# A change to a kernel

A Trainium2 kernel in Tile for eight cores. Each change is traced through the code before it is run; then its result is given, and at the end why.

## The reference

~~~python
import numpy as np
import jax
import jax.numpy as jnp
def _softmax(x, axis=-1):
    return jax.nn.softmax(x, axis=axis)
def _gelu(x):
    return jax.nn.gelu(x, approximate=True)
def _silu(x):
    return jax.nn.silu(x)
def _sigmoid(x):
    return jax.nn.sigmoid(x)
def _layernorm(x, axis=-1, eps=1e-05):
    m = jnp.mean(x, axis=axis, keepdims=True)
    v = jnp.var(x, axis=axis, keepdims=True)
    return (x - m) / jnp.sqrt(v + eps)
def _scatter_add(tgt, idx, src, axis=0):
    return tgt.at[idx].add(src)
def _segment_sum(src, seg, n):
    return jax.ops.segment_sum(src, seg, n)
kernel_name = 'mk_macaron_d1_jaxref_r8_cf4d0b'
def setup_float32(seed: int=0):
    np.random.seed(seed)
    _w = jnp.asarray
    def _L0_attn_setup():
        import jax, jax.numpy as jnp
        import numpy as np
        B, L, D_MODEL = (2, 256, 128)
        NH, FD = (16, 16)
        HD = D_MODEL // NH
        EPS = 1e-12
        def taylor_exp(x):
            d = x.shape[-1]
            rd = np.sqrt(float(d))
            rrd = np.sqrt(rd)
            r2 = np.sqrt(2.0)
            x2 = (x[..., :, None] * x[..., None, :]).reshape(x.shape[:-1] + (d * d,)) / (rd * r2)
            ones = jnp.ones(x.shape[:-1] + (1,), dtype=x.dtype)
            return jnp.concatenate([ones, x / rrd, x2], axis=-1)
        key = jax.random.key(0)
        ks = jax.random.split(key, 5)
        x = jax.random.normal(ks[0], (B, L, D_MODEL), dtype=jnp.float32)
        s = 0.02
        Wq = jax.random.normal(ks[1], (D_MODEL, NH * FD), dtype=jnp.float32) * s
        Wk = jax.random.normal(ks[2], (D_MODEL, NH * FD), dtype=jnp.float32) * s
        Wv = jax.random.normal(ks[3], (D_MODEL, NH * HD), dtype=jnp.float32) * s
        Wo = jax.random.normal(ks[4], (NH * HD, D_MODEL), dtype=jnp.float32) * s
        return {'x': x, 'Wq': Wq, 'Wk': Wk, 'Wv': Wv, 'Wo': Wo}
    _L0_attn_in = _L0_attn_setup()
    def _L0_ffn_setup():
        import jax, jax.numpy as jnp
        import numpy as np
        B, S, D, H = (8, 128, 128, 512)
        E, R = (3, 8)
        SCALING = 1.0 / R
        def _mole(x, W, b, A, Bm, Rw):
            gates = jax.nn.softmax(jnp.einsum('bsd,de->bse', x, Rw), axis=-1)
            base = jnp.einsum('bsd,dh->bsh', x, W) + b
            z = jnp.einsum('bsd,edr->ebsr', x, A)
            zg = z * jnp.transpose(gates, (2, 0, 1))[..., None]
            lora = jnp.einsum('ebsr,erh->bsh', zg, Bm)
            return base + SCALING * lora
        key = jax.random.key(0)
        ks = jax.random.split(key, 12)
        s = lambda k, shape, scale: jax.random.normal(k, shape, dtype=jnp.float32) * scale
        return {'x': s(ks[0], (B, S, D), 1.0), 'W1': s(ks[1], (D, H), D ** (-0.5)), 'b1': jnp.zeros((H,), jnp.float32), 'A1': s(ks[2], (E, D, R), D ** (-0.5)), 'B1': s(ks[3], (E, R, H), 0.0) + s(ks[4], (E, R, H), R ** (-0.5)), 'R1': s(ks[5], (D, E), D ** (-0.5)), 'W2': s(ks[6], (H, D), H ** (-0.5)), 'b2': jnp.zeros((D,), jnp.float32), 'A2': s(ks[7], (E, H, R), H ** (-0.5)), 'B2': s(ks[8], (E, R, D), R ** (-0.5)), 'R2': s(ks[9], (H, E), H ** (-0.5))}
    _L0_ffn_in = _L0_ffn_setup()
    _d = {'L0_attn_x': _L0_attn_in['x'], 'L0_attn_Wq': _L0_attn_in['Wq'], 'L0_attn_Wk': _L0_attn_in['Wk'], 'L0_attn_Wv': _L0_attn_in['Wv'], 'L0_attn_Wo': _L0_attn_in['Wo'], 'L0_ffn_W1': _L0_ffn_in['W1'], 'L0_ffn_b1': _L0_ffn_in['b1'], 'L0_ffn_A1': _L0_ffn_in['A1'], 'L0_ffn_B1': _L0_ffn_in['B1'], 'L0_ffn_R1': _L0_ffn_in['R1'], 'L0_ffn_W2': _L0_ffn_in['W2'], 'L0_ffn_b2': _L0_ffn_in['b2'], 'L0_ffn_A2': _L0_ffn_in['A2'], 'L0_ffn_B2': _L0_ffn_in['B2'], 'L0_ffn_R2': _L0_ffn_in['R2']}
    _x0 = _d['L0_attn_x']
    _d['L0_attn_x'] = jax.random.normal(jax.random.fold_in(jax.random.key(0), 1), (32, 256, 128), dtype=_x0.dtype)
    del _x0
    return _d
def reference_float32(L0_attn_x, L0_attn_Wq, L0_attn_Wk, L0_attn_Wv, L0_attn_Wo, L0_ffn_W1, L0_ffn_b1, L0_ffn_A1, L0_ffn_B1, L0_ffn_R1, L0_ffn_W2, L0_ffn_b2, L0_ffn_A2, L0_ffn_B2, L0_ffn_R2):
    def _L0_attn_ref(x, Wq, Wk, Wv, Wo):
        import jax, jax.numpy as jnp
        import numpy as np
        B, L, D_MODEL = (2, 256, 128)
        NH, FD = (16, 16)
        HD = D_MODEL // NH
        EPS = 1e-12
        def taylor_exp(x):
            d = x.shape[-1]
            rd = np.sqrt(float(d))
            rrd = np.sqrt(rd)
            r2 = np.sqrt(2.0)
            x2 = (x[..., :, None] * x[..., None, :]).reshape(x.shape[:-1] + (d * d,)) / (rd * r2)
            ones = jnp.ones(x.shape[:-1] + (1,), dtype=x.dtype)
            return jnp.concatenate([ones, x / rrd, x2], axis=-1)
        b, l, _ = x.shape
        q = (x @ Wq).reshape(b, l, NH, FD).transpose(0, 2, 1, 3)
        k = (x @ Wk).reshape(b, l, NH, FD).transpose(0, 2, 1, 3)
        v = (x @ Wv).reshape(b, l, NH, HD).transpose(0, 2, 1, 3)
        qf = taylor_exp(q)
        kf = taylor_exp(k)
        A = jnp.einsum('bhnd,bhmd->bhnm', qf, kf)
        A = jnp.tril(A)
        y = jnp.einsum('bhnm,bhme->bhne', A, v)
        z = 1.0 / (jnp.einsum('bhld,bhld->bhl', qf, jnp.cumsum(kf, axis=2)) + EPS)
        y = y * z[..., None]
        y = y.transpose(0, 2, 1, 3).reshape(b, l, NH * HD)
        return y @ Wo
    def _L0_ffn_ref(x, W1, b1, A1, B1, R1, W2, b2, A2, B2, R2):
        import jax, jax.numpy as jnp
        import numpy as np
        B, S, D, H = (8, 128, 128, 512)
        E, R = (3, 8)
        SCALING = 1.0 / R
        def _mole(x, W, b, A, Bm, Rw):
            gates = jax.nn.softmax(jnp.einsum('bsd,de->bse', x, Rw), axis=-1)
            base = jnp.einsum('bsd,dh->bsh', x, W) + b
            z = jnp.einsum('bsd,edr->ebsr', x, A)
            zg = z * jnp.transpose(gates, (2, 0, 1))[..., None]
            lora = jnp.einsum('ebsr,erh->bsh', zg, Bm)
            return base + SCALING * lora
        h = _mole(x, W1, b1, A1, B1, R1)
        h = jax.nn.relu(h)
        return _mole(h, W2, b2, A2, B2, R2)
    x = L0_attn_x
    x = x + 0.5 * _L0_ffn_ref(_layernorm(x, axis=-1), L0_ffn_W1, L0_ffn_b1, L0_ffn_A1, L0_ffn_B1, L0_ffn_R1, L0_ffn_W2, L0_ffn_b2, L0_ffn_A2, L0_ffn_B2, L0_ffn_R2)
    x = x + _L0_attn_ref(_layernorm(x, axis=-1), L0_attn_Wq, L0_attn_Wk, L0_attn_Wv, L0_attn_Wo)
    x = x + 0.5 * _L0_ffn_ref(_layernorm(x, axis=-1), L0_ffn_W1, L0_ffn_b1, L0_ffn_A1, L0_ffn_B1, L0_ffn_R1, L0_ffn_W2, L0_ffn_b2, L0_ffn_A2, L0_ffn_B2, L0_ffn_R2)
    return x
_drawn_inputs = setup_float32
def setup_float32(seed=0):
    import zlib
    import numpy as np
    out = dict(_drawn_inputs(seed))
    spreads = {'L0_ffn_b1': (0.0, 0.1), 'L0_ffn_b2': (0.0, 0.1)}
    factors = {'L0_attn_Wq': 8.0,
     'L0_attn_Wk': 8.0,
     'L0_attn_Wv': 4.787,
     'L0_attn_Wo': 5.316,
     'L0_ffn_R2': 3.334}
    for name, (base, spread) in spreads.items():
        noise = np.random.default_rng([zlib.crc32(name.encode()), seed]).standard_normal(out[name].shape)
        drawn = base * np.exp(spread * noise) if base else spread * noise
        out[name] = jnp.asarray(drawn.astype(out[name].dtype))
    for name, factor in factors.items():
        out[name] = (out[name] * factor).astype(out[name].dtype)
    return out
def setup_inputs():
    return {k: jnp.asarray(v).astype(jnp.bfloat16) for k, v in setup_float32(0).items()}
def reference(**inputs):
    out = reference_float32(**{k: v.astype(jnp.float32) for k, v in inputs.items()})
    return jax.tree.map(lambda v: v.astype(jnp.bfloat16), out)
~~~

## The kernel

This version passes the check below.

~~~python
from contextlib import ExitStack
import concourse.bass as bass
from concourse import mybir
from concourse.libnrt import (
    PhysicalAddress,
    get_dma_mask_from_physical,
    logical_to_physical_core_id,
)
ACT = mybir.ActivationFunctionType
ALU = mybir.AluOpType
AX = mybir.AxisListType
F32 = mybir.dt.float32
BF16 = mybir.dt.bfloat16
NB = 4
EPS_LN = 1e-5
EPS_Z = 1e-12
def input_shard_spec():
    return {"L0_attn_x": (("core_a", "core_b", "hbm"), None, None)}
ORDER = """
0G 2D w w w w w w w w w w w w w w w 33P3 27D 28D 5G 4D 29D 34D 30G w w w w w 9P4 1D 31G 10A 11D w w
w 35P3 36D w 191P4 37D 12P5 186D 38G 192A 185D 32G 8G 39A 187D w 193P4 13A 40D 348P6 41D 42D 23G
194D 188A 43D 195D 343D w w w 44P3 46P0 189A 342D 45A 49P5 196D 349D 197A 47P 344D 190A 198D 50P
199D 345A 200D 22G 48D 204P3 51A 350P1 207P6 201G 3G 351D 52P4 346A 202P2 26D 53P 347A 24G 352D
203A 54D 353D 25G 55D 205P 354A 56D 208P 355D 356D 57A 206A 64P2 58D 59D 65P 60D 357D 209A 61D 358G
500D w w 62P3 210P1 499D 505P5 63D 211P 359P4 501D 506A 66P 212D 20P3 502G 360A 213D 67D w 14P5 21A
214G 68D 7G 503G 361P3 215A 15A 69D 17A 362P 216D 19A 70D 222P2 218D 217D 507P0 71D 364P6 219G 508D
72A 18D 504G 509D 6G 220P1 16D 365P 73A 510D 221A 223P 75D 511A 74D 366A 224P 512D 513D 76P1 514D
518P5 225D 515G 77A 521P0 226D 363A 516P6 227D 78P1 517D 83P2 228D 79A 80D 81P4 84A 522P 229D 82D
367P3 230G 85P1 523A 519P 231G 368P 86D 87P44 520A 105P20 114P65 369D 370D 123P0 88A 115D 371G 233G
99P1c 120P57 102P0d 372A 106A 232G 96P4b 116N 374D 100A 373D 234P6 379P3 375D 103D 121A 376G 111P2f
93P1e 235A 122G 377P5 380P 97A 104N 378D 238P6 107D 89G 524P0 94A 381P 239D 236P4 101G 112A 525P
133P 98G 240P5 383D 129P 237A 135P 526D 113G 382D 128P 90P61 108P15 385D 117P26 241A 384D 95G 527D
132P 118A 130P 386D 127P 528G 109D 124P 387G 242P5 126P 529A 91A 119G 271P20 250P44 253P3f 243A
110N 531D 131P 388G 530D 272D 251A 134P 265P1d 256P67 262P09 254A 92G 274P58 277P42 389G 273N 532D
257A 390D 125P 533G 536P2 275A 258D 534P3 537P 263A 535D 391P6 266A 538P 392D 259P5b 268P33 136A
540D 278A 247P1c 542D 137A 539D 279G 393P4 248A 252D 541D 395P6 138D 255G 269A 397P2 260D 396A 270G
399P0 280P0 394A 249G 261N 276D 139P3 398A 267G 244P5e 410P61 404P15 407P46 140D 264D 400A 543D
291P 245A 405D 284P 544G 285P 287P 283P 545G 408A 292P 289P 282P 416P38 401P0f 411A 406N 246D
419P4a 546G 413P17 434P59 547G 417D 402A 428P63 420A 548P2 286P 290P 418N 412D 281P 549A 288P 421G
414D 141P3 435A 554P4 403G 429A 409G 552P2 415N 293D 142D 555A 550P0 430G 294D 553A 425P14 422P32
431P5d 295D 436G 551D 556P6 426A 437P0 557D 432A 296P4 427G 441P 143D 149P1 144D 423A 297D 570P0e
576P50 433G 145D 150A 424D 558P31 567P6b 561P4c 146G 571A 577D 147G 446P 151P2 568A 298P1 439P 444P
440P 562A 578N 152D 447P 299D 569G 445P 449P 443P 153D 559A 448P 148G 301D 442P 154G 438P 563D
564P49 585P14 591P5a 155A 582P05 450A 560G 157D 588P68 156D 579P37 300D 451A 573P22 572G 586A 452D
592D 589A 594P0 587G 306P1 580A 453P6 590G 601P 593N 307D 565A 599P 596P 302D 162P5 158D 581G 583D
454A 604P 566G 595P 303A 598P 574A 308P4 455P1 165P3 584N 159D 304A 309D 575G 160P0 310D 605P 456D
602P 311G 606P 161A 597P 600P 457D 312A 603P 305A 463P2 458D 163P 607A 313D 314D 459D 608A 315D
166P 464A 316G 609D 460A 465P2 164A 317P0 610P4 466D 319P1 467D 461A 611D 318A 322P5 468D 612P6
469A 320P 167A 470D 613D 168P4 323P 321A 471D 169P 472D 614D 620P2 473G 479P6 462A 170D 615D 324A
171D 474P0 621D 476P3 172G 475D 325P1 616D 326P 173A 622P0 477P 617A 327D 623D 480P 174D 175D 618A
624D 633P2 478A 176D 328D 625G 481D 180P5 329G 626A 177G 181P 330A 619A 627D 178P4 628D 482P6 629D
483P 331D 179A 636P3 630D 333D 484D 631P0 332D 182P 485D 337P4 334G 632D 183D 486G 634P 184D 487A
335P1 637P 635A 656G 336D 338P 489D 488D 339P 638A 490D 639P2 494P0 491G 340D 341D 640P 651P5 657G
641D 492P3 652P 642D 493A 495P 643D 644A 496P 645D 646D 647D 498D 648G 497D w w w w w w w w w w w
649P6 658G 650A 653P 654D 655D 659G
"""
class Slot:
    def __init__(self, tag):
        self.tag, self.idx = tag, 0
class Node:
    def __init__(self, num, cost, deps, emit, get, rel, tie, t0, need):
        self.num, self.cost, self.deps, self.emit = num, cost, deps, emit
        self.get, self.rel, self.tie, self.t0, self.need = get, rel, tie, t0, need
class Graph:
    def __init__(self):
        self.nodes = []
    def add(self, cost, deps, emit, get=(), rel=(), tie=None, t0=0.0, need=None):
        deps = [d if isinstance(d, tuple) else (d, 0.0) for d in deps if d is not None]
        node = Node(len(self.nodes), cost, deps, emit, get, rel, tie, t0, need)
        self.nodes.append(node)
        return node
    def issue(self, order, filler):
        names = {"P": "PE", "A": "ACT", "D": "DVE", "G": "POOL", "S": "SP", "N": "NONE"}
        for token in order.split():
            if token == "w":
                filler()
                continue
            cut = next(k for k, c in enumerate(token) if c in names)
            node = self.nodes[int(token[:cut])]
            for slot, c in zip(node.get, token[cut + 1 :]):
                slot.idx = int(c, 16)
            node.emit(names[token[cut]])
def kernel(tc, ins, outs):
    nc = tc.nc
    out = outs[0]
    x_in = ins["L0_attn_x"]
    with ExitStack() as st:
        st.enter_context(tc.manual_schedule())
        cst = st.enter_context(tc.tile_pool(name="cst", bufs=1))
        per = st.enter_context(tc.tile_pool(name="per", bufs=1))
        ps = st.enter_context(tc.tile_pool(name="ps", bufs=1, space=bass.MemoryType.PSUM))
        bank = [ps.tile([128, 512], F32, name=f"bank{k}") for k in range(7)]
        bankY = ps.tile([128, 512], F32, name="bankY")
        bufA = [cst.tile([128, 512], BF16, name=f"A{k}") for k in range(16)]
        def psum(slot, dt=F32):
            v = bank[slot.idx][:]
            return v if dt == F32 else v.bitcast(BF16)
        graph = Graph()
        add = graph.add
        xb = [cst.tile([128, 2, 128], BF16, name=f"xb{b}") for b in range(NB)]
        def load_x(b):
            nc.sync.dma_start(out=xb[b][:], in_=x_in[b].rearrange("(p j) d -> p j d", j=2))
        raw1 = cst.tile([128, 27], BF16, name="raw1")
        raww1 = cst.tile([128, 512], BF16, name="raww1")
        rawqk = cst.tile([128, 512], BF16, name="rawqk")
        rawv = cst.tile([128, 128], BF16, name="rawv")
        ra1 = cst.tile([128, 27], BF16, name="ra1")
        w1 = cst.tile([128, 512], BF16, name="w1")
        ra2 = cst.tile([128, 4, 27], BF16, name="ra2")
        w2 = cst.tile([128, 4, 128], BF16, name="w2")
        wq = cst.tile([128, 2, 2, 128], BF16, name="wq")
        wk = cst.tile([128, 2, 128], BF16, name="wk")
        wv = cst.tile([128, 128], BF16, name="wv")
        wo = cst.tile([128, 128], BF16, name="wo")
        b1z = cst.tile([128, 2, 512], BF16, name="b1z")
        b2z = cst.tile([128, 2, 128], BF16, name="b2z")
        load_x(0)
        nc.scalar.dma_start(out=raw1[:, 0:3], in_=ins["L0_ffn_R1"][:, :])
        nc.sync.dma_start(
            out=raw1[:, 3:27].rearrange("d (e r) -> d e r", e=3),
            in_=ins["L0_ffn_A1"][:, :, :].rearrange("e d r -> d e r"),
        )
        nc.scalar.dma_start(out=raww1[:], in_=ins["L0_ffn_W1"][:, :])
        nc.scalar.preload_act_table_set("natural_log_exp_and_others")
        load_x(1)
        still = cst.tile([128, 128], BF16, name="still")
        nc.vector.memset(still[:], 0.0)
        epsl = cst.tile([128, 1], F32, name="epsl")
        nc.vector.memset(epsl[:], EPS_LN)
        idn = cst.tile([128, 128], BF16, name="idn")
        nc.gpsimd.memset(idn[:], 1.0)
        nc.gpsimd.affine_select(idn[:], idn[:], pattern=[[1, 128]], compare_op=ALU.is_equal, fill=0.0, base=0, channel_multiplier=-1)
        nc.vector.memset(b1z[:], 0.0)
        nc.vector.memset(b2z[:], 0.0)
        nc.sync.dma_start(out=b1z[0:24, 0, :], in_=ins["L0_ffn_B1"][:, :, :].rearrange("e r h -> (e r) h"))
        nc.sync.dma_start(out=b1z[24:25, 0, :], in_=ins["L0_ffn_b1"][:].rearrange("(o h) -> o h", o=1))
        load_x(2)
        nc.sync.dma_start(out=ra2[:, :, 0:3], in_=ins["L0_ffn_R2"][:, :].rearrange("(c p) e -> p c e", p=128))
        for e in range(3):
            nc.sync.dma_start(
                out=ra2[:, :, 3 + 8 * e : 11 + 8 * e],
                in_=ins["L0_ffn_A2"][e].rearrange("(c p) r -> p c r", p=128),
            )
        nc.sync.dma_start(out=w2[:], in_=ins["L0_ffn_W2"][:, :].rearrange("(c p) d -> p c d", p=128))
        nc.sync.dma_start(out=b2z[0:24, 0, :], in_=ins["L0_ffn_B2"][:, :, :].rearrange("e r h -> (e r) h"))
        nc.sync.dma_start(out=b2z[24:25, 0, :], in_=ins["L0_ffn_b2"][:].rearrange("(o h) -> o h", o=1))
        nc.sync.dma_start(out=rawqk[:, 0:256], in_=ins["L0_attn_Wq"][:, :])
        nc.sync.dma_start(out=rawqk[:, 256:512], in_=ins["L0_attn_Wk"][:, :])
        nc.sync.dma_start(out=rawv[:], in_=ins["L0_attn_Wv"][:, :])
        load_x(3)
        nc.sync.dma_start(out=wo[:], in_=ins["L0_attn_Wo"][:, :])
        NZ = 2 * NB
        zgs = cst.tile([128, NZ, 128], BF16, name="zgs")
        nc.vector.memset(zgs[:, 0:2, :], 0.0)
        mhalf = cst.tile([128, 2], F32, name="mhalf")
        nc.vector.memset(mhalf[:], -0.5)
        eps2 = cst.tile([128, 1], F32, name="eps2")
        nc.vector.memset(eps2[:], 2.0 * EPS_Z)
        cmat = cst.tile([128, 128], BF16, name="cmat")
        nc.vector.tensor_scalar(cmat[:], idn[:], -1.0 / 128.0, None, ALU.add)
        tri = cst.tile([128, 256], BF16, name="tri")
        triq = cst.tile([128, 256], BF16, name="triq")
        vaug = [cst.tile([128, 2, 16, 9], BF16, name=f"vaug{k}") for k in range(NB)]
        def mm(o, lhsT, rhs, start, stop):
            nc.tensor.matmul(o, lhsT=lhsT, rhs=rhs, start=start, stop=stop, skip_group_check=True)
        def filler():
            mm(bankY[:, 384:512], still[:], still[:], True, True)
        def veng(e):
            return nc.vector if e == "DVE" else nc.gpsimd
        def set_const(t, v, n):
            return add({"DVE": 10 + 0.53 * n, "POOL": 20 + 0.86 * n}, [], lambda e: veng(e).memset(t, v))
        def make_tri(e):
            nc.gpsimd.memset(tri[:], 1.0)
            nc.gpsimd.affine_select(tri[:], tri[:], pattern=[[1, 256]], compare_op=ALU.is_ge, fill=0.0, base=0, channel_multiplier=-1)
        n_tri = add({"POOL": 585}, [], make_tri)
        n_triq = add(
            {"DVE": 140, "POOL": 380}, [n_tri], lambda e: veng(e).tensor_scalar(triq[:], tri[:], 0.25, None, ALU.mult)
        )
        n_zgs = [None, set_const(zgs[:, 2:4, :], 0.0, 256), set_const(zgs[:, 4:NZ, :], 0.0, 512)]
        n_va = [set_const(vaug[b][:, :, :, 8:9], 1.0, 32) for b in range(NB)]
        n_wq0 = set_const(wq[:], 0.0, 512)
        def evac(dst, src, n, slot, deps, scale=None):
            def emit(e):
                if scale is not None:
                    if e == "ACT":
                        nc.scalar.activation(dst, src(psum(slot)), ACT.Copy, scale=scale)
                    else:
                        nc.vector.tensor_scalar(dst, src(psum(slot)), scale, None, ALU.mult)
                elif e == "ACT":
                    nc.scalar.copy(dst, src(psum(slot)))
                else:
                    nc.vector.tensor_copy(dst, src(psum(slot)))
            return add({"ACT": 60 + 0.83 * n, "DVE": 70 + 1.04 * n}, deps, emit, rel=[slot])
        def center(n, src, t0, parts):
            p = Slot("P")
            pe = add({"PE": (n, 1)}, [], lambda e: mm(psum(p)[:, 0:n], cmat[:], src, True, True), get=[p], t0=t0)
            def part(dst, a, b, scale):
                return evac(dst, lambda v: v[:, a:b], b - a, p, [pe], scale=scale)
            return [part(*q) for q in parts]
        n_ra1 = center(27, raw1[:], 2900, [(ra1[:, 0:3], 0, 3, 1.0), (ra1[:, 3:27], 3, 27, 0.125)])
        n_w1 = center(512, raww1[:], 3600, [(w1[:], 0, 512, 1.0)])
        pqk = Slot("P")
        n = add({"PE": (512, 1)}, [], lambda e: mm(psum(pqk), cmat[:], rawqk[:], True, True), get=[pqk], t0=8200)
        def parity(v, k):
            return v.rearrange("p (g e f) -> p g e f", e=2, f=16)[:, :, k, :]
        n_wq = [
            evac(parity(wq[:, hf, k, :], k), (lambda hf, k: lambda v: parity(v[:, 128 * hf : 128 * hf + 128], k))(hf, k), 64, pqk, [n, n_wq0])
            for hf in range(2)
            for k in range(2)
        ]
        n_wk = evac(wk[:].rearrange("p a b -> p (a b)"), lambda v: v[:, 256:512], 256, pqk, [n])
        n_wv = center(128, rawv[:], 8600, [(wv[:], 0, 128, 1.0)])
        n_ra2 = add(
            {"DVE": 94, "POOL": 412},
            [],
            lambda e: veng(e).tensor_scalar(ra2[:, :, 3:27], ra2[:, :, 3:27], 0.125, None, ALU.mult),
            t0=6300,
        )
        def spread(w, n, t0, scale):
            return add(
                {"DVE": 70 + 0.26 * n, "POOL": 150 + 0.9 * n},
                [],
                lambda e: veng(e).tensor_scalar(w[32:57, 1, :], w[0:25, 0, :], scale, None, ALU.mult),
                t0=t0,
            )
        def halve(v, n, t0, deps):
            return add(
                {"DVE": 70 + 0.26 * n, "POOL": 150 + 0.9 * n}, deps, lambda e: veng(e).tensor_scalar(v, v, 0.5, None, ALU.mult), t0=t0
            )
        n_b1z = spread(b1z, 512, 4200, 1.0)
        n_b2z = halve(b2z[0:25, 0, :], 128, 7300, [spread(b2z, 128, 7300, 0.5)])
        n_w2 = halve(w2[:], 512, 7200, [])
        def stats(key, src, deps, rs, t0, std=None, zeroed=None):
            stt = per.tile([128, 2, 6], F32, name=f"stt{key}")
            mv = per.tile([128, 2, 2], F32, name=f"mv{key}")
            ln = per.tile([128, 2], F32, name=f"ln{key}")
            def bn(t):
                return add({"DVE": 202}, [deps[t]], lambda e: nc.vector.bn_stats(stt[:, t, :], src[:, t, :]), t0=t0)
            def aggr(e):
                for t in range(2):
                    nc.vector.bn_aggr(mv[:, t, :], stt[:, t, :])
            a = add({"DVE": 150}, [bn(0), bn(1)], aggr)
            def first(e):
                if e == "ACT":
                    nc.scalar.activation(ln[:], mv[:, :, 1], ACT.Ln, bias=epsl[:], scale=1.0)
                else:
                    nc.gpsimd.tensor_scalar(ln[:], mv[:, :, 1], EPS_LN, None, ALU.add)
            def second(e):
                if e == "ACT":
                    nc.scalar.activation(rs[:], ln[:], ACT.Exp, scale=-0.5)
                else:
                    nc.gpsimd.tensor_tensor(rs[:], ln[:], mhalf[:], ALU.pow)
            def third(e):
                if e == "ACT":
                    nc.scalar.activation(std, ln[:], ACT.Exp, scale=0.5)
                else:
                    nc.gpsimd.tensor_tensor(std, ln[:], rs[:], ALU.mult)
            n1 = add({"ACT": 188, "POOL": 177}, [a], first)
            n2 = add({"ACT": 95, "POOL": 664}, [n1], second, tie=n1)
            if std is None:
                return n2
            n3 = add({"ACT": 95, "POOL": 146}, [n2, zeroed], third, tie=n1)
            return n2, n3
        def transposed(key, deps, *src, t0=0.0):
            n = 128 * len(src)
            p = Slot("P")
            o = per.tile([128, n], BF16, name=f"tr{key}")
            def emit(e):
                tp = psum(p, BF16)
                for k, v in enumerate(src):
                    nc.tensor.transpose(tp[:, 128 * k : 128 * k + 128], v, idn[:])
            def copy(e):
                tp = psum(p, BF16)[:, 0:n]
                if e == "ACT":
                    nc.scalar.copy(o[:], tp)
                else:
                    nc.vector.tensor_copy(o[:], tp)
            pe = add({"PE": (n, len(src))}, deps, emit, get=[p], t0=t0)
            return o, add({"DVE": 67 + 0.52 * n, "ACT": 52 + 0.83 * n}, [pe], copy, rel=[p])
        def gates(key, p, deps, n_rs, rs, zg, before):
            mx = per.tile([128, 2], F32, name=f"mx{key}")
            ee = per.tile([128, 2, 3], F32, name=f"ee{key}")
            sm = per.tile([128, 2], F32, name=f"sm{key}")
            rc = per.tile([128, 2], F32, name=f"rc{key}")
            ze = per.tile([128, 2, 24], F32, name=f"ze{key}")
            def g():
                return psum(p)[:, 0:64].rearrange("p (t c) -> p t c", c=32)
            def wide(v, n=3):
                return v[:].unsqueeze(2).to_broadcast([128, 2, n])
            def weigh(e):
                nc.vector.tensor_tensor(
                    ze[:].rearrange("p t (e r) -> p t e r", e=3),
                    g()[:, :, 3:27].rearrange("p t (e r) -> p t e r", e=3),
                    ee[:].unsqueeze(3).to_broadcast([128, 2, 3, 8]),
                    ALU.mult,
                )
            zg2 = zg.rearrange("p (t c) -> p t c", c=32)[:, 0:2, 0:24]
            n1 = add({"DVE": 71}, deps, lambda e: nc.vector.reduce_max(mx[:], g()[:, :, 0:3], axis=AX.X))
            n2 = add({"DVE": 75}, [n1], lambda e: nc.vector.tensor_tensor(ee[:], g()[:, :, 0:3], wide(mx), ALU.subtract))
            n3 = add({"DVE": 75, "POOL": 155}, [n2, n_rs], lambda e: veng(e).tensor_tensor(ee[:], ee[:], wide(rs), ALU.mult))
            n4 = add({"ACT": 98}, [n3], lambda e: nc.scalar.activation(ee[:], ee[:], ACT.Exp))
            n5 = add({"DVE": 75}, [n4], lambda e: nc.vector.reduce_sum(sm[:], ee[:], axis=AX.X))
            n6 = add({"DVE": 119}, [n4], weigh, rel=[p])
            n7 = add({"DVE": 81}, [n5], lambda e: nc.vector.reciprocal(rc[:], sm[:]))
            return add(
                {"DVE": 119, "POOL": 222},
                [n6, n7, before],
                lambda e: veng(e).tensor_tensor(zg2, ze[:], wide(rc, 24), ALU.mult),
            )
        def ffn(key, n, src, deps, dst, t0=0.0):
            rs = per.tile([128, 2], F32, name=f"rs{key}")
            zg = zgs[:, n]
            zeroed = n_zgs[0 if n < 2 else 1 if n < 4 else 2]
            stdcol = zg.rearrange("p (t c) -> p t c", c=32)[:, 0:2, 24]
            n_rs, n_std = stats(key, src, deps, rs, t0, stdcol, zeroed)
            xT, n_xT = transposed(key, deps, src[:, 0, :], src[:, 1, :], t0=t0)
            def pick(e):
                g = psum(pg)[:, 0:64].rearrange("p (t c) -> p t c", c=32)
                for t in range(2):
                    mm(g[:, t, 0:27], xT[:, 128 * t : 128 * t + 128], ra1[:], True, True)
            pg = Slot("P")
            n_g = add({"PE": (54, 2)}, [n_xT] + n_ra1, pick, get=[pg])
            n_zg = gates(key + "a", pg, [n_g], n_rs, rs, zg, zeroed)
            zt, n_zt = transposed(key + "z", [n_zg, n_std], zg)
            h = per.tile([128, 4, 256], BF16, name=f"h{key}")
            def half(c2):
                p = Slot("P")
                def base(e):
                    for k in range(2):
                        c = 2 * c2 + k
                        mm(psum(p)[:, 256 * k : 256 * k + 256], w1[:, 128 * c : 128 * c + 128], xT[:], k == 0, False)
                def lora(e):
                    for k in range(2):
                        c = 2 * c2 + k
                        for t in range(2):
                            o = psum(p)[:, 256 * k + 128 * t : 256 * k + 128 * t + 128]
                            mm(o, b1z[:, t, 128 * c : 128 * c + 128], zt[:], False, k == 1 and t == 1)
                def relu(e):
                    o = h[:, 2 * c2 : 2 * c2 + 2, :].rearrange("p a b -> p (a b)")
                    if e == "ACT":
                        nc.scalar.activation(o, psum(p), ACT.Relu)
                    else:
                        nc.vector.tensor_scalar(o, psum(p), 0.0, None, ALU.max)
                n1 = add({"PE": (512, 2)}, [n_xT] + n_w1, base, get=[p])
                n2 = add({"PE": (512, 4)}, [n1, n_zt, n_b1z], lora)
                return add({"ACT": 478, "DVE": 598}, [n2], relu, rel=[p])
            n_h = [half(0), half(1)]
            pg2, po = Slot("P"), Slot("P")
            def pick2(c2):
                def emit(e):
                    g = psum(pg2)[:, 0:64].rearrange("p (t c) -> p t c", c=32)
                    for c in (2 * c2, 2 * c2 + 1):
                        for t in range(2):
                            mm(g[:, t, 0:27], h[:, c, 128 * t : 128 * t + 128], ra2[:, c, :], c == 0 and t == 0, c == 3)
                return emit
            def down(c2):
                def emit(e):
                    for c in (2 * c2, 2 * c2 + 1):
                        for t in range(2):
                            mm(psum(po)[:, 128 * t : 128 * t + 128], h[:, c, 128 * t : 128 * t + 128], w2[:, c, :], c == 0 and t == 0, False)
                return emit
            n_g = add({"PE": (108, 4)}, [n_h[0], n_ra2], pick2(0), get=[pg2])
            n_g = add({"PE": (108, 4)}, [n_g, n_h[1]], pick2(1))
            n_zg = gates(key + "b", pg2, [n_g], n_rs, rs, zg, n_zt)
            zt2, n_zt2 = transposed(key + "y", [n_zg], zg)
            n_o = add({"PE": (512, 4)}, [n_h[0], n_w2], down(0), get=[po])
            n_o = add({"PE": (512, 4)}, [n_o, n_h[1]], down(1))
            def lora2(e):
                for t in range(2):
                    mm(psum(po)[:, 128 * t : 128 * t + 128], zt2[:], b2z[:, t, :], False, t == 1)
            n_o = add({"PE": (256, 2)}, [n_o, n_zt2, n_b2z], lora2)
            def close(t):
                def emit(e):
                    nc.vector.scalar_tensor_tensor(
                        dst[:, t, :], psum(po)[:, 128 * t : 128 * t + 128], rs[:, t : t + 1], src[:, t, :], ALU.mult, ALU.add
                    )
                return add({"DVE": 263}, [n_o, n_rs], emit, rel=[po])
            return [close(0), close(1)]
        TILES = [(0, 0, g) for g in range(4)] + [(0, 1, g) for g in range(4)] + [(1, 0, g) for g in range(4)]
        def project(b, src, deps):
            key = f"A{b}"
            rs = per.tile([128, 2], F32, name=f"rs{key}")
            n_rs = stats(key, src, deps, rs, 0.0)
            dg = per.tile([128, 2, 128], BF16, name=f"dg{key}")
            def diag(t):
                def emit(e):
                    if e == "DVE":
                        nc.vector.tensor_scalar(dg[:, t, :], idn[:], rs[:, t : t + 1], None, ALU.mult)
                    else:
                        nc.gpsimd.tensor_scalar(dg[:, t, :], idn[:], rs[:, t : t + 1], 0.0, ALU.mult, ALU.add)
                return add({"DVE": 163, "POOL": 340}, [n_rs], emit)
            p, pk, pv = Slot("P"), Slot("P"), Slot("P")
            def turn(e):
                for t in range(2):
                    mm(psum(p)[:, 128 * t : 128 * t + 128], src[:, t, :], dg[:, t, :], True, True)
            n = add({"PE": (256, 2)}, [diag(0), diag(1)], turn, get=[p])
            xT = per.tile([128, 256], BF16, name=f"xT{key}")
            n_x = evac(
                xT[:].rearrange("d (p j) -> d j p", j=2),
                lambda v: v[:, 0:256].rearrange("d (j p) -> d j p", j=2),
                256,
                p,
                [n],
            )
            z = per.tile([128, 2, 2, 256], BF16, name=f"z{key}")
            kT = per.tile([128, 2, 256], BF16, name=f"kT{key}")
            def queries(hf):
                pq = Slot("P")
                def emit(e):
                    for k in range(2):
                        mm(psum(pq)[:, 256 * k : 256 * k + 256], wq[:, hf, k, :], xT[:], True, True)
                n = add({"PE": (512, 2)}, [n_x] + n_wq, emit, get=[pq])
                return evac(z[:, hf].rearrange("p a b -> p (a b)"), lambda v: v[:, 0:512], 512, pq, [n])
            def keys(e):
                for hf in range(2):
                    mm(psum(pk)[:, 256 * hf : 256 * hf + 256], wk[:, hf, :], xT[:], True, True)
            n = add({"PE": (512, 2)}, [n_x, n_wk], keys, get=[pk])
            if b == 0:
                n_k = [evac(kT[:, hf, :], (lambda hf: lambda v: v[:, 256 * hf : 256 * hf + 256])(hf), 256, pk, [n]) for hf in range(2)]
            else:
                n_k = [evac(kT[:].rearrange("p a b -> p (a b)"), lambda v: v[:, 0:512], 512, pk, [n])] * 2
            n_z = [queries(0), queries(1)]
            def values(e):
                for kb in range(2):
                    mm(psum(pv)[:, 128 * kb : 128 * kb + 128], xT[:, 128 * kb : 128 * kb + 128], wv[:], True, True)
            n = add({"PE": (256, 2)}, [n_x] + n_wv, values, get=[pv])
            n_v = evac(
                vaug[b][:, :, :, 0:8].rearrange("p k h e -> p (k h) e"),
                lambda v: v[:, 0:256].rearrange("p (kh e) -> p kh e", e=8),
                256,
                pv,
                [n, n_va[b]],
            )
            return kT, z, n_k, n_z, n_v
        def attend(b, kT, z, n_k, n_z, n_v, x1b, deps, x2b):
            key = f"Y{b}"
            va = vaug[b]
            vf = va[:].rearrange("p k h e -> p k (h e)")
            y = bankY[:, 0:288].rearrange("p (t c) -> p t c", c=144)
            sy = Slot("Y")
            def ones_part(e):
                mm(y[:, 0, :], tri[:, 0:128], vf[:, 0, :], True, False)
                mm(y[:, 1, :], tri[:, 128:256], vf[:, 0, :], False, False)
                mm(y[:, 1, :], tri[:, 0:128], vf[:, 1, :], False, False)
            masked = []
            def tile(kb, hf, g):
                sa, p = Slot("A"), Slot("S")
                rows = slice(32 * g, 32 * g + 32)
                nh = 4 if kb else 2
                heads = [8 * f + 2 * g + k for f in ((0, 1) if kb else (hf,)) for k in range(2)]
                def scores(e):
                    if kb == 0:
                        mm(psum(p), kT[rows, hf, 0:128], z[rows, hf], True, True)
                    else:
                        for f in range(2):
                            mm(psum(p)[:, 256 * f : 256 * f + 256], kT[rows, f, 128:256], z[rows, f, :, 128:256], True, True)
                def square(e):
                    o = bufA[sa.idx][:]
                    if e == "ACT":
                        nc.scalar.activation(o, psum(p), ACT.Square, scale=0.25, bias=1.0)
                    else:
                        w = 512 // nh
                        nc.vector.scalar_tensor_tensor(
                            o.rearrange("p (h c) -> p h c", h=nh),
                            psum(p).rearrange("p (h c) -> p h c", h=nh),
                            4.0,
                            triq[:, 0:w].unsqueeze(1).to_broadcast([128, nh, w]),
                            ALU.add,
                            ALU.mult,
                        )
                        nc.vector.tensor_tensor(o, o, o, ALU.mult)
                def causal(e):
                    if e == "NONE":
                        return
                    d = bufA[sa.idx][:].rearrange("p (h c) -> p h c", h=nh)[:, :, 0:128]
                    if e == "DVE":
                        nc.vector.tensor_tensor(d, d, tri[:, 0:128].unsqueeze(1).to_broadcast([128, nh, 128]), ALU.mult)
                    else:
                        nc.gpsimd.affine_select(d, d, pattern=[[0, nh], [1, 128]], compare_op=ALU.is_ge, fill=0.0, base=0, channel_multiplier=-1)
                n = add({"PE": (512, 1)}, n_k + n_z if kb else [n_k[hf], n_z[hf]], scores, get=[p, sa])
                n.row = g
                n_q = add({"ACT": 478, "DVE": 957}, [n, n_triq], square, rel=[p])
                n_m = add(
                    {"POOL": 579 if kb else 351, "DVE": 70 + 67 * nh, "NONE": 0},
                    [n_q],
                    causal,
                    tie=n_q,
                    need={"POOL": "ACT", "DVE": "ACT", "NONE": "DVE"},
                )
                masked.append((n_m, sa, heads))
            for spec in TILES:
                tile(*spec)
            n_y = add({"PE": (432, 3)}, [n_v, n_tri], ones_part, get=[sy])
            def gather(n, kb):
                n_m, sa, heads = masked[n]
                def emit(e):
                    A = bufA[sa.idx]
                    for i, hd in enumerate(heads):
                        if kb == 0:
                            for t in range(2):
                                mm(y[:, t, 9 * hd : 9 * hd + 9], A[:, 256 * i + 128 * t : 256 * i + 128 * t + 128], va[:, 0, hd, :], False, False)
                        else:
                            mm(y[:, 1, 9 * hd : 9 * hd + 9], A[:, 128 * i : 128 * i + 128], va[:, 1, hd, :], False, False)
                return add({"PE": (36, 4)}, [n_y, n_m], emit, rel=[sa])
            n_av = [gather(n, spec[0]) for n, spec in enumerate(TILES)]
            y4 = y.rearrange("p t (h e) -> p t h e", e=9)
            rd = per.tile([128, 2, 16], F32, name=f"rd{key}")
            yn = per.tile([128, 2, 128], BF16, name=f"yn{key}")
            def guard(e):
                if e == "DVE":
                    nc.vector.tensor_scalar(rd[:], y4[:, :, :, 8], 2.0 * EPS_Z, None, ALU.add)
                else:
                    nc.scalar.activation(rd[:], y4[:, :, :, 8], ACT.Ln, bias=eps2[:], scale=1.0)
            def invert(e):
                if e == "DVE":
                    nc.vector.reciprocal(rd[:], rd[:])
                else:
                    nc.scalar.activation(rd[:], rd[:], ACT.Exp, scale=-1.0)
            def divide(e):
                nc.vector.tensor_tensor(
                    yn[:].rearrange("p t (h e) -> p (t h) e", e=8),
                    bankY[:, 0:288].rearrange("p (th e) -> p th e", e=9)[:, :, 0:8],
                    rd[:].rearrange("p t h -> p (t h)").unsqueeze(2).to_broadcast([128, 32, 8]),
                    ALU.mult,
                )
            n1 = add({"DVE": 98, "ACT": 200}, n_av, guard)
            n2 = add({"DVE": 269, "ACT": 107}, [n1], invert, tie=n1)
            n3 = add({"DVE": 335}, [n2], divide, rel=[sy])
            yT, n4 = transposed(key, [n3], yn[:, 0, :], yn[:, 1, :])
            p = Slot("P")
            yv = yT[:].rearrange("f (p j) -> f j p", j=2)
            def project_out(e):
                for j in range(2):
                    mm(psum(p)[:, 128 * j : 128 * j + 128], yv[:, j, :], wo[:], True, True)
            def residual(e):
                nc.vector.tensor_tensor(
                    x2b[:].rearrange("p t c -> p (t c)"), psum(p)[:, 0:256], x1b[:].rearrange("p t c -> p (t c)"), ALU.add
                )
            n5 = add({"PE": (256, 2)}, [n4], project_out, get=[p], t0=9300)
            n6 = add({"DVE": 331}, [n5] + deps, residual, rel=[p])
            return n6, [m for m, _, _ in masked]
        x1 = [per.tile([128, 2, 128], BF16, name=f"x1_{b}") for b in range(NB)]
        x2 = [per.tile([128, 2, 128], BF16, name=f"x2_{b}") for b in range(NB)]
        xo = [per.tile([128, 2, 128], BF16, name=f"xo_{b}") for b in range(NB)]
        recv = per.tile([128, NB, 8, 2, 128], BF16, name="recv")
        outv = out.rearrange("(r b) (p j) d -> p r b j d", r=8, j=2)
        with tc.collective(replica_groups=[list(range(8))], shared_outs=[recv[:]], sems=NB) as cc:
            state = {"first": True}
            def ship(b):
                for arm in tc.SwitchCoreId([mybir.EngineType.Pool, mybir.EngineType.SP], n=128):
                    rank = arm.logical % 8
                    p0 = logical_to_physical_core_id(arm.logical - rank, 0)
                    dst = PhysicalAddress.from_phys(p0)
                    if rank == 0:
                        if state["first"]:
                            cc.wait_entry_barrier(synchronizes=[recv[:]])
                        inc = 0
                        for r in range(1, 8):
                            src = logical_to_physical_core_id(arm.logical + r, 0)
                            inc += bin(get_dma_mask_from_physical(src, p0)).count("1")
                        cc.wait_inc(cc.sems[b], inc, acquire=[recv[:, b]])
                        nc.sync.dma_start(out=outv[:, 0, b], in_=xo[b][:])
                        nc.sync.dma_start(out=outv[:, 1:8, b], in_=recv[:, b, 1:8])
                    else:
                        cc.remote_dma(
                            recv[:, b, rank],
                            xo[b][:],
                            remote_sem=cc.sems[b],
                            pid=dst.pnc,
                            routing_id=dst.rid,
                            dma_engine_mask=get_dma_mask_from_physical(int(arm), p0),
                        )
                state["first"] = False
            last, final = [], []
            for b in range(NB):
                n_x1 = ffn(f"F{b}", b, xb[b], [None, None], x1[b], t0=(2050, 3650, 4650, 8900)[b])
                kT, z, n_k, n_z, n_v = project(b, x1[b], n_x1)
                n_x2, last = attend(b, kT, z, n_k, n_z, n_v, x1[b], n_x1, x2[b])
                final.append(ffn(f"G{b}", NB + b, x2[b], [n_x2, n_x2], xo[b]))
            for b in range(NB):
                add({"POOL": 450}, final[b] + last, (lambda b: lambda e: ship(b))(b))
            graph.issue(ORDER, filler)
~~~

## The check

Each version is built for the chip and then run in the instruction-level simulator with its race detector on. The run must end, and the outputs must be finite and agree with the reference within bounds. A version can fail by a data race, a semaphore race, a deadlock, NaN or inf, wrong values, a read of memory that it has not written, or a refusal by the build. The simulator fills memory that was never written with NaN and refuses most reads of bytes that still belong to an earlier tile. Tile gives a tile its slot at its first write; tiles of one tag take their slots in the order in which the code first writes them, while other ready work may be reordered; a deadlock over slots is found when the kernel is built. The race detector takes semaphore waits and drains, with what follows from them, as order. Queue order serves between TensorE's matmuls and transposes, except in the row-tile case below; on another engine it does not order a compute instruction's write after an earlier compute instruction's read, whatever the distance. It also counts as data races, when nothing orders them, two engines on one PSUM bank and 32-partition quadrant, reads included; two matmuls from different row tiles of one tiling mode into one bank and quadrant; and two Pool instructions in which different Q7 cores both read or both write the same 16 partitions, the cores being counted from each operand's start partition. A wait on an engine's compute instruction covers its earlier compute instructions. Most reads of SBUF or PSUM bytes last written under another tensor's name are refused, padding included.

## Change 1, to the kernel above

~~~diff
--- before.py
+++ after.py
@@ -17,42 +17,42 @@
 def input_shard_spec():
     return {"L0_attn_x": (("core_a", "core_b", "hbm"), None, None)}
 ORDER = """
-0G 2D w w w w w w w w w w w w w w w 33P3 27D 28D 5G 4D 29D 34D 30G w w w w w 9P4 1D 31G 10A 11D w w
-w 35P3 36D w 191P4 37D 12P5 186D 38G 192A 185D 32G 8G 39A 187D w 193P4 13A 40D 348P6 41D 42D 23G
-194D 188A 43D 195D 343D w w w 44P3 46P0 189A 342D 45A 49P5 196D 349D 197A 47P 344D 190A 198D 50P
-199D 345A 200D 22G 48D 204P3 51A 350P1 207P6 201G 3G 351D 52P4 346A 202P2 26D 53P 347A 24G 352D
-203A 54D 353D 25G 55D 205P 354A 56D 208P 355D 356D 57A 206A 64P2 58D 59D 65P 60D 357D 209A 61D 358G
-500D w w 62P3 210P1 499D 505P5 63D 211P 359P4 501D 506A 66P 212D 20P3 502G 360A 213D 67D w 14P5 21A
-214G 68D 7G 503G 361P3 215A 15A 69D 17A 362P 216D 19A 70D 222P2 218D 217D 507P0 71D 364P6 219G 508D
-72A 18D 504G 509D 6G 220P1 16D 365P 73A 510D 221A 223P 75D 511A 74D 366A 224P 512D 513D 76P1 514D
-518P5 225D 515G 77A 521P0 226D 363A 516P6 227D 78P1 517D 83P2 228D 79A 80D 81P4 84A 522P 229D 82D
-367P3 230G 85P1 523A 519P 231G 368P 86D 87P44 520A 105P20 114P65 369D 370D 123P0 88A 115D 371G 233G
-99P1c 120P57 102P0d 372A 106A 232G 96P4b 116N 374D 100A 373D 234P6 379P3 375D 103D 121A 376G 111P2f
-93P1e 235A 122G 377P5 380P 97A 104N 378D 238P6 107D 89G 524P0 94A 381P 239D 236P4 101G 112A 525P
-133P 98G 240P5 383D 129P 237A 135P 526D 113G 382D 128P 90P61 108P15 385D 117P26 241A 384D 95G 527D
-132P 118A 130P 386D 127P 528G 109D 124P 387G 242P5 126P 529A 91A 119G 271P20 250P44 253P3f 243A
-110N 531D 131P 388G 530D 272D 251A 134P 265P1d 256P67 262P09 254A 92G 274P58 277P42 389G 273N 532D
-257A 390D 125P 533G 536P2 275A 258D 534P3 537P 263A 535D 391P6 266A 538P 392D 259P5b 268P33 136A
-540D 278A 247P1c 542D 137A 539D 279G 393P4 248A 252D 541D 395P6 138D 255G 269A 397P2 260D 396A 270G
-399P0 280P0 394A 249G 261N 276D 139P3 398A 267G 244P5e 410P61 404P15 407P46 140D 264D 400A 543D
-291P 245A 405D 284P 544G 285P 287P 283P 545G 408A 292P 289P 282P 416P38 401P0f 411A 406N 246D
-419P4a 546G 413P17 434P59 547G 417D 402A 428P63 420A 548P2 286P 290P 418N 412D 281P 549A 288P 421G
-414D 141P3 435A 554P4 403G 429A 409G 552P2 415N 293D 142D 555A 550P0 430G 294D 553A 425P14 422P32
-431P5d 295D 436G 551D 556P6 426A 437P0 557D 432A 296P4 427G 441P 143D 149P1 144D 423A 297D 570P0e
-576P50 433G 145D 150A 424D 558P31 567P6b 561P4c 146G 571A 577D 147G 446P 151P2 568A 298P1 439P 444P
-440P 562A 578N 152D 447P 299D 569G 445P 449P 443P 153D 559A 448P 148G 301D 442P 154G 438P 563D
-564P49 585P14 591P5a 155A 582P05 450A 560G 157D 588P68 156D 579P37 300D 451A 573P22 572G 586A 452D
-592D 589A 594P0 587G 306P1 580A 453P6 590G 601P 593N 307D 565A 599P 596P 302D 162P5 158D 581G 583D
-454A 604P 566G 595P 303A 598P 574A 308P4 455P1 165P3 584N 159D 304A 309D 575G 160P0 310D 605P 456D
-602P 311G 606P 161A 597P 600P 457D 312A 603P 305A 463P2 458D 163P 607A 313D 314D 459D 608A 315D
-166P 464A 316G 609D 460A 465P2 164A 317P0 610P4 466D 319P1 467D 461A 611D 318A 322P5 468D 612P6
-469A 320P 167A 470D 613D 168P4 323P 321A 471D 169P 472D 614D 620P2 473G 479P6 462A 170D 615D 324A
-171D 474P0 621D 476P3 172G 475D 325P1 616D 326P 173A 622P0 477P 617A 327D 623D 480P 174D 175D 618A
-624D 633P2 478A 176D 328D 625G 481D 180P5 329G 626A 177G 181P 330A 619A 627D 178P4 628D 482P6 629D
-483P 331D 179A 636P3 630D 333D 484D 631P0 332D 182P 485D 337P4 334G 632D 183D 486G 634P 184D 487A
-335P1 637P 635A 656G 336D 338P 489D 488D 339P 638A 490D 639P2 494P0 491G 340D 341D 640P 651P5 657G
-641D 492P3 652P 642D 493A 495P 643D 644A 496P 645D 646D 647D 498D 648G 497D w w w w w w w w w w w
-649P6 658G 650A 653P 654D 655D 659G
+3G 6D w w w w w w w w w w w w w w w 33P6 28D 2G 34D 4G 8G 27D w w w w w 9P4 0G 29D 11A 10D 30A w w
+w 35P6 31A 36D w 191P4 37D 12P1 32A 186D 38G 192A 185D 1G 39A 187D w 193P3 13A 23G 40D 41D 42D 194D
+188A 43D 342D w w w w w 348P1 44P2 189A 46P0 195D 343D 45A 49P4 196D 349D 197A 47P 344D 190A 198D
+50P 199D 345A 200D 22G 48D 350P2 204P5 346A 51A 201G 351D w w 52P0 347A 352D 202P3 26D 53P 207P4
+353G 203A 54D 24D 354A 55D 205P 25G 56D 208P 355D 356D 57A 357D 206A 64P6 58D 358G 59D 14P3 60D
+209A 65P 61D 500D 62P0 359P5 499D 210P2 19A 63D 211P 505P1 360A 501D 66P 17A 212D 364P4 15D 502G
+506A 213D 68D 365P 18A 214G 16A 67D 503G 361P0 215A 70D 366A 362P 216D 69D 507P3 222P1 218D 504G
+217D 363A 508D 71D 219G 20P2 509D 72A 21D 220P4 367P6 510D 368P 73A 223P 221A 75D 511A 521P4 74D
+512D 369D 76P0 513D 224P 514D 370D 515D 77A 371G 226D w w w 516P3 372A 225D 83P5 517A 374D 78P2
+227D 84A 85P3 228D 81P0 79D 522P 80A 229D 82A 86D 230G 105P5d 108P1e 373D 231G 523D 99P30 106A
+90P24 120P67 114P0c 375D 100A 91D 376G 518P5 107G 519P 115A 233G 109A 92N 121D 232G w w 87P05 93P2a
+102P36 520A 234P4 110G 379P1 103A 122N 235D 101G 377P6 380P 5G 116G 378D 238P5 94A 104D 240P4 88A
+239D 242P6 381P 236P3 243A 383D 89G 111P03 117P22 241A 237D 95G 524P6 123P0 118A 525P 382D 130P
+277P41 112A 385D 256P58 262P1f 119G 384D 96P2d 271P39 526D 278A 386D 247P0b 527D 97D 387G 272A w w
+131P 528G 388G 135P 126P 133P 529A 134P 257A 125P 98N 531D 113G 250P4a 390D 253P6c 248A 530D 263D
+129P 389G 124P 254A 132P 128P 249G 127P 391P5 251A 279G 268P66 274P0e 264N 532D 259P2d 392D 244P14
+265P32 136A 269A 275D 255G 536P4 533G 395P5 137A 266A 258G 537P 399P6 252G 276N 138D 245A 393P0
+400D 273G 534P3 280P0 260A 535D 397P1 396D 267G w 538P 394A 284P 261G 287P 139P3 540D 398A 270G
+539D 404P5f 410P63 401P0c 140D 291P 542D 405A 246G 431P10 541D 428P47 413P35 434P2e 402A 543D 288P
+414D 286P 544G 285P w 292P 435A 545G 290P w 141P0 282P 432A 289P w 281P 415N 429D 546G 422P2b
+416P32 411A 407P58 425P11 547G 423A 283P 406G 430N 142D 548P6 433G 426A 419P44 293D 549D 149P0 408A
+294D 436G 552P1 150D 550P2 417A 295D 427G 554P6 553D 551A 437P0 448P 409G 439P 296P3 144D 555A 446P
+424G 442P 297D 561P19 564P21 420A 412G 403D 570P56 573P6f 576P0d 143D 567P35 418G 565A 145D 441P
+445P 421G 568D w w w w w w 438P 577A 566G 298P4 571A w 449P 146G 447P 569N 299D w 444P 147G 440P
+574A w 443P 300D 306P3 556P0 450D 562A 572G 7D 558P50 579P62 588P2b 451D 575G 582P4e 301D 557A 452D
+578G 589A 591P0c 585P14 307D 563G 559D 583A 308P3 453P2 590G 580A w w w 151P4 594P0 584G 597P 560N
+152D 592A 454D w w 601P 309D 153D 455P5 581G 302D 586A 603P 310D 154D w w 595P 456D 593G 598P 155A
+596P 303A 600P 587D 605P 599P 602P 304A 157D 606P 156D 604P 311G 305A 457D 463P1 148G 322P5 158D
+607A 458D 159G 165P6 464D 608A 459D 312A 465P1 609D 160P0 162P2 460A 161A 313D 466D 461A 610P4 314D
+163P 467D 315D 468D 611A 166P 316D 469A 317P0 462A 612P4 164A 471D 319P3 318D 470D 613D 323P 167A
+320P 472D 615D 473G 324A 620P4 614D 168P2 169P 474P1 616D 479P0 621A 170D 475D 476P6 617G 321A 171D
+622P5 618G 172D 477P 623D 173A 480P 624D 478A 174D 325P3 175D 326P 176D 180P4 625D 177G 327D 626A
+481A 482P1 328D 636P6 627D 628D 329G 629D 178P2 619G 181P 630D 330A 179D 483P 631P5 332D 633P0 331D
+484D 632D 182P 333D 485D 637P 334G 486D 184D 634P 487A 638A 183D 335P2 337P5 336D 338P 656G 488D
+635A 490D 339P 489D 491G 341D w w w 639P4 640P 340D 492P6 494P3 641D 493A 657G 651P1 642D 643D 495P
+644A 496P 645D 646D 647D 498D 648G 497D w w 649P6 652P 658G 650D 653P 655D 654D 659G
 """
 class Slot:
     def __init__(self, tag):
@@ -163,8 +163,10 @@
         vaug = [cst.tile([128, 2, 16, 9], BF16, name=f"vaug{k}") for k in range(NB)]
         def mm(o, lhsT, rhs, start, stop):
             nc.tensor.matmul(o, lhsT=lhsT, rhs=rhs, start=start, stop=stop, skip_group_check=True)
+        warmed = []
         def filler():
-            mm(bankY[:, 384:512], still[:], still[:], True, True)
+            mm(bankY[:, 384:512], still[:], still[:], not warmed, False)
+            warmed.append(True)
         def veng(e):
             return nc.vector if e == "DVE" else nc.gpsimd
         def set_const(t, v, n):
~~~

### Trace

1. The diff, in order.
   - Hunk 1 replaces the `ORDER` string. It changes issue order, the engine of some nodes, the PSUM bank of every `P`/`S` slot (`bank0` to `bank6`), the `bufA` index of every `A` slot, and where `w` stands.
   - Hunk 2 changes `filler`. `bankY[:, 384:512]` is written with `start=not warmed, stop=False` instead of `True, True`, and a Python list `warmed` is added. No tile, shape, semaphore or tag changes.

2. Numbering. `add` numbers nodes in call order: 0 `tri`, 1 `triq`, 2-3 `zgs`, 4-7 `vaug`, 8 `wq` zero, 9-11 `ra1`, 12-13 `w1`, 14-19 `wq`/`wk`, 20-21 `wv`, 22 `ra2`, 23 `b1z`, 24-25 `b2z`, 26 `w2`. Each ffn has 42 nodes, each `project` 18 for b=0 and 17 after, each `attend` 56. So F0 27-68, A0 69-86, Y0 87-142, G0 143-184, F1 185-226, A1 227-243, Y1 244-299, G1 300-341, F2 342-383, A2 384-400, Y2 401-456, G2 457-498, F3 499-540, A3 541-557, Y3 558-613, G3 614-655, ships 656-659. The new string ends at 659, so the count agrees.

3. `issue` checks no dependency; it only emits. Could a reader be emitted before its writer? The moved setup nodes:
   - `0G` comes before `1G`, and both before `91D`, the first DVE `square`, which reads `triq`. `123P0` reads `tri` later still.
   - `2G` precedes `347A` (n=2) and `504G` (n=3). `3G` is first of all, before `148G`, `305A`, `462A`, `619G`.
   - `4G` precedes `86D`, `5G` precedes `243A`, `6D` precedes `400D`. The late `7D` precedes `557A`, and `594P0` follows.
   - `8G` precedes `17A 15D 18A 16A`; all four and `19A` precede `83P5` and `78P2`.
   - `22G` precedes `52P0`, `26D` precedes `64P6`, `24D 25G` precede `66P`, `23G` precedes `47P`, `21D` precedes `85P3`.
   No setup reader runs ahead of its writer.

4. A first trip, F0: `33P6 28D 34D 27D 29D 30A 35P6 31A 36D 37D 32A 38G 39A 40D 41D 42D 43D 44P2 46P0 45A 49P4 47P 50P 48D 51A 52P0 53P`. `34D` empties bank6 before `35P6`; `10D` and `11A` both precede `35P6` and empty bank4 before `191P4`. `38G` has `31A` behind it. `44P2` has `43D` and `32A`. In `217D`/`218D` and `157D 156D 158D` the order of weigh, sum and reciprocal varies, but each reciprocal follows its sum and each zg product follows both inputs. The other ffns close in the same walk: for G3, `616D 617G 618G`, `625D`, `619G`, `630D`, `631P5`.

5. Banks: is one retaken before its last evacuation is emitted? That would overwrite live data.
   - Bank3: `193P3`/`199D`, `202P3`/`203A`, `14P3`/`19A 17A 15D 18A 16A`, `507P3`/`513D`, `516P3`/`517A`, `85P3`/`86D`, `99P30`/`100A`, `102P36`/`103A`, `236P3`/`237D`, `271P39`/`272A`, `265P32`/`266A`, `534P3`/`535D`, `139P3`/`140D`, `413P35`/`414D`, `416P32`/`417A`, `296P3`/`297D`, `567P35`/`568D`, `306P3`/`307D`, `308P3`/`314D`, `319P3`/`321A`, `325P3`/`332D`, `494P3`. Each reader stands before the next taker.
   - Bank4 middle: `521P4`/`523D`, `234P4`/`235D`, `240P4`/`241A`, `277P41`/`278A`, `250P4a`/`251A`, `536P4`/`539D`, `428P47`/`429D`, `419P44`/`420A`, `298P4`/`299D`, `582P4e`/`583A`, `151P4`/`157D`, `610P4`/`611A`, `612P4`/`613D`, `620P4`/`621A`, `180P4`/`183D`, `639P4`. Closed.
   - Two-reader slots: `64P6` needs `68D` and `67D` before `367P6`, present; `222P1` needs `226D` and `225D` before `108P1e`, present; `78P2` needs `79D` and `80A` before `90P24`, present.
   - Banks 0, 1, 2, 5 and 6 followed the same way show no early retake; `591P0c` waits behind `557A`, `160P0` behind `592A`.

6. `bufA`: a slot is free once its gather is emitted. Y0 uses d,e,0,4,7,c,5,a,6,3,2 and then `96P2d` after `130P` (tile 6) has freed d. Y1 takes fresh 1, 8, f, 9, b, then a after `126P`, c after `133P`, 6 after `129P`, e after `131P`, d after `127P`, 4 after `125P`, 2 after `134P`. Y2's `404P5f` follows `287P`, `401P0c` follows `284P`, `434P2e` follows `291P`, `416P32` follows `288P`, `407P58` follows `285P`, `425P11` follows `292P`, `419P44` follows `281P`. Y3's `564P21` follows `446P`, `567P35` follows `442P`, `558P50` follows `448P`, `591P0c` follows `438P`, `585P14` follows `444P`. None is taken early.

7. Causal masks. `N` returns without masking, which is right only where `square` ran on DVE with `triq`. The `N` tokens are 92, 98, 122, 264, 276, 415, 430, 560, 569; their squares are `91D 97D 121D 263D 275D 414D 429D 559D 568D`. Masks on `G` or `D` (`104D`, `403D`, `587D` included) follow ACT squares. Each of the four sets of gathers has twelve entries after its `n_y` and after its own mask, for example `604P` after `587D` and `606P` after `593G`.

8. Ties. Chains stay on one engine: `72A 73A`, `136A 137A`, `293D 294D`, `450D 451D`, `502G 503G 504G`, `146G 147G 148G`, `617G 618G 619G`. Every engine letter occurs in the node's cost table.

9. The filler. Now `w` stands inside a Y accumulation: two follow `272A` after `123P0`, others follow `267G`, `568D` and `592A`. Does a filler disturb y? The Trainium skill's PSUM page states that a `first_mm` matmul clears written-bits over the whole 2 KiB bank in the quadrants it writes. The old `True` would therefore have made later gathers overwrite y. The new one passes `True` only on the first `w`, after `6D`, long before `123P0`. Every later filler has start False, adds or overwrites only columns 384-511, and y uses columns 0-287. Closed by `not warmed`.

10. The opposite direction: `ones_part` starts with `True` on `y[:, 0, :]` and clears the filler columns' bits. The next filler overwrites with `still`'s zero product. Nothing reads those columns, and the first filler overwrites unwritten bytes rather than adding to NaN. `stop=False` is harmless: the page says `last_mm` has no observable effect, and `skip_group_check=True` stands on the call.

11. PSUM conflict: `452D` (DVE reading `bankY`) is followed by three fillers before `594P0`, on disjoint columns. Is the PE write ordered behind the read? Both go through the one tensor `bankY`, and Tile serialises any same-bank pair of two engines within a tensor, by bank rather than byte. In the other direction, the guards read bytes written by gathers issued after the in-window fillers; the Trainium skill's TensorE page says matmuls complete in program order, so that wait covers the fillers. Closed.

12. Row tiles: `scores` uses rows 32g with K=32. Consecutive score tiles occupy different banks, and a bank returns only after an ACT or DVE evacuation, on which the new PE write must wait. Fillers and gathers in `bankY` use all 128 rows. No cross-row-tile pair shares an unevacuated bank.

13. Ships: `656G` follows `184D 183D`, `657G` follows `341D 340D`, `658G` follows `498D 497D`, `659G` is last after `655D 654D`. The `state["first"]` barrier still falls in ship 0 and the semaphore indices are untouched. Pool work after a waiting ship (`491G`, `648G`) needs nothing from the remote side in a cycle, since each core's xo is computed locally and rank 0 waits only for the senders.

14. Weighing: the reorder keeps dependencies, slots and mask pairing. The riskiest access is the filler inside an open y group, closed by `not warmed`; next is the filler behind `452D`, closed by bank-level dependency tracking on `bankY`. The forecast is a pass.

Verdict before the run: it passes the check (chance of passing: 92 in 100).

### Result

The version passed the check.

## Why change 1 passed

A near version gave wrong values:

~~~text
AssertionError: relative error 1.242256e-01 > 2e-2
assert 0.12422561256281173 < 0.02
~~~

From that version to this one:

~~~diff
--- before.py
+++ after.py
@@ -164,6 +164,8 @@
         def mm(o, lhsT, rhs, start, stop):
             nc.tensor.matmul(o, lhsT=lhsT, rhs=rhs, start=start, stop=stop, skip_group_check=True)
+        warmed = []
         def filler():
-            mm(bankY[:, 384:512], still[:], still[:], True, True)
+            mm(bankY[:, 384:512], still[:], still[:], not warmed, False)
+            warmed.append(True)
         def veng(e):
             return nc.vector if e == "DVE" else nc.gpsimd
~~~

The easiest place to break is a filler issued inside an open `y` accumulation. The new `ORDER` puts 19 `w` tokens between an `ones_part` and the last gather of its group: 2 in Y0 (after `272A`), 4 in Y1, 9 in Y2, 4 in Y3. Each filler writes `bankY[:, 384:512]`, outside `y` in `bankY[:, 0:288]`, but in the same bank and on all four quadrants. The deciding rule is the Trainium skill's PSUM page: a `first_mm` matmul clears the written-bits of the whole 2 KiB bank there, not the data, and the next matmul without that flag overwrites.

With `True, True`, the two fillers after `272A` clear the bits that `123P0` and `130P` set, so `131P` and later gathers replace part of the sums instead of adding to them. That gives finite, wrong values and raises nothing, which fits the near version's `relative error 1.242256e-01 > 2e-2`; the differing lines are only the filler's. `not warmed` leaves the flag on the first `w` alone, long before `123P0`. Later fillers multiply zeros and touch only columns that nobody reads. In the kernel before the change the same `True, True` was safe because its `ORDER` has no `w` between any `ones_part` and that group's last gather.

On a chip. No chip run of this version is shown, and a pass in the simulator leaves that open.

The trace in hindsight. The forecast was right, and step 9 decided it with the true cause. Step 12 is false: "Consecutive score tiles occupy different banks". `114P0c` and the next score tile, `87P05`, both take bank0, with row groups g=1 and g=0; the evacuation `115A` between them is what orders them. Step 9 also says fillers follow "`592A`"; `454D` stands between, and the window is the same. Step 1 overstates the slot changes with "every": `9P4` and `46P0` keep their banks, and `120P57` becomes `120P67` with the same `bufA` index 7. Step 13's "a waiting ship" rested on a guess: `cc.wait_inc` by default executes nothing and itself holds no engine; later accesses to `recv[:, b]` wait. The pass settles, for the simulator, the doubts of steps 11 and 12 about `bankY` and row tiles.

To carry over. When a reordering moves dummy matmuls into an open PSUM accumulation, check their start flag against the whole bank and every quadrant written, not against the columns they write.
